# A change to a kernel

A Trainium2 kernel in Tile. Each change is traced through the code before it is run; then its result is given, and at the end why.

## The inputs

From the reference program:

~~~python
kernel_name = 'mk_seq_postln_d1_jaxref_r8_7f11da'
def setup_inputs(seed: int=0):
    np.random.seed(seed)
    _w = jnp.asarray
    def _L0_attn_setup():
        import jax, jax.numpy as jnp
        import numpy as np
        B, S, E, H = (2, 256, 256, 16)
        D = E // H
        NEG = -1e+30
        def alibi_slopes(n_heads):
            return jnp.asarray(2.0 ** (-8.0 * np.arange(1, n_heads + 1) / n_heads), dtype=jnp.float32)
        key = jax.random.key(seed)
        ks = jax.random.split(key, 5)
        sc = 0.02
        return {'x': jax.random.normal(ks[0], (B, S, E), dtype=jnp.float32), 'Wq': jax.random.normal(ks[1], (E, E), dtype=jnp.float32) * sc, 'Wk': jax.random.normal(ks[2], (E, E), dtype=jnp.float32) * sc, 'Wv': jax.random.normal(ks[3], (E, E), dtype=jnp.float32) * sc, 'Wo': jax.random.normal(ks[4], (E, E), dtype=jnp.float32) * sc, 'bo': jnp.zeros((E,), dtype=jnp.float32)}
    _L0_attn_in = _L0_attn_setup()
    def _L0_ffn_setup():
        import jax, jax.numpy as jnp
        import numpy as np
        H = 256
        E = 64
        I = 64
        SI = 64
        TOP_K = 8
        B, T = (2, 64)
        key = jax.random.key(seed)
        ks = jax.random.split(key, 8)
        s = 0.02
        return {'h': jax.random.normal(ks[0], (B, T, H), jnp.float32), 'gate_w': jax.random.normal(ks[1], (E, H), jnp.float32) * s, 'gu_w': jax.random.normal(ks[2], (E, 2 * I, H), jnp.float32) * s, 'dp_w': jax.random.normal(ks[3], (E, H, I), jnp.float32) * s, 'sh_gate_w': jax.random.normal(ks[4], (SI, H), jnp.float32) * s, 'sh_up_w': jax.random.normal(ks[5], (SI, H), jnp.float32) * s, 'sh_down_w': jax.random.normal(ks[6], (H, SI), jnp.float32) * s, 'sh_gate1_w': jax.random.normal(ks[7], (1, H), jnp.float32) * s}
    _L0_ffn_in = _L0_ffn_setup()
    _d = {'L0_attn_x': _L0_attn_in['x'], 'L0_attn_Wq': _L0_attn_in['Wq'], 'L0_attn_Wk': _L0_attn_in['Wk'], 'L0_attn_Wv': _L0_attn_in['Wv'], 'L0_attn_Wo': _L0_attn_in['Wo'], 'L0_attn_bo': _L0_attn_in['bo'], 'L0_ffn_gate_w': _L0_ffn_in['gate_w'], 'L0_ffn_gu_w': _L0_ffn_in['gu_w'], 'L0_ffn_dp_w': _L0_ffn_in['dp_w'], 'L0_ffn_sh_gate_w': _L0_ffn_in['sh_gate_w'], 'L0_ffn_sh_up_w': _L0_ffn_in['sh_up_w'], 'L0_ffn_sh_down_w': _L0_ffn_in['sh_down_w'], 'L0_ffn_sh_gate1_w': _L0_ffn_in['sh_gate1_w']}
    _x0 = _d['L0_attn_x']
    _d['L0_attn_x'] = jax.random.normal(jax.random.fold_in(jax.random.key(seed), 1), (4, 512, 256), dtype=_x0.dtype)
    del _x0
    return _d
~~~

## The kernel

This version passes the check below. Parts that the changes do not touch are left out, as marked.

~~~python
from contextlib import ExitStack
import concourse.bass as bass
import concourse.tile as tile
from concourse import mybir
from concourse.masks import make_identity
from concourse._compat import with_exitstack
FP = mybir.dt.float32
I32 = mybir.dt.int32
BF = mybir.dt.bfloat16
AF = mybir.ActivationFunctionType
ALU = mybir.AluOpType
AX = mybir.AxisListType
P = 128
HEADS, HD = 16, 16
TOP = 8
NEG = -1.0e30
BIG = 3.0e38
EPS = 1.0e-5
LIMIT = 1.0e30
AFTER = mybir.DependencyInfo(mybir.DependencyClass.Sync, mybir.DependencyReason.DATA)
SLOTS = 112
QUAD = 4
MOVE = 4
LAG = 2
LATER = 4
def slope(h):
    return 2.0 ** (-8.0 * (h + 1) / HEADS)
@with_exitstack
def general_path(
    ctx: ExitStack,
    tc: tile.TileContext,
    x, wq, wk, wv, wo, bo, qscale, gate, gu, dp, shgu, shdp, out,
):
    nc = tc.nc
    B, S, E = x.shape
    NT = S // P
    KC = E // P
    NE = gate.shape[2] - 1
    NP = NE // 2
    GUC = 4
    DPC = 8
    const = ctx.enter_context(tc.tile_pool(name="g_const", bufs=1))
    wpool = ctx.enter_context(tc.tile_pool(name="g_wpool", bufs=1))
    xpool = ctx.enter_context(tc.tile_pool(name="g_xpool", bufs=3))
    apool = ctx.enter_context(tc.tile_pool(name="g_apool", bufs=1))
    tpool = ctx.enter_context(tc.tile_pool(name="g_tpool", bufs=2))
    ppool = ctx.enter_context(tc.tile_pool(name="g_ppool", bufs=2))
    small = ctx.enter_context(tc.tile_pool(name="g_small", bufs=4))
    mpool = ctx.enter_context(tc.tile_pool(name="g_mpool", bufs=3))
    dram = ctx.enter_context(tc.tile_pool(name="g_dram", bufs=2, space=bass.MemoryType.DRAM))
    ps_s = ctx.enter_context(tc.tile_pool(name="g_ps_s", bufs=2, space=bass.MemoryType.PSUM))
    ps_a = ctx.enter_context(tc.tile_pool(name="g_ps_a", bufs=2, space=bass.MemoryType.PSUM))
    ps_m = ctx.enter_context(tc.tile_pool(name="g_ps_m", bufs=1, space=bass.MemoryType.PSUM))
    xs = {}
    def load_x(b):
        xs[b] = xpool.tile([P, NT, E], FP, tag="x", name=f"x_{b}")
        nc.sync.dma_start(out=xs[b], in_=x[b].rearrange("(t p) e -> p t e", p=P))
    load_x(0)
    w_sb = {}
    for name, src in (("q", wq), ("k", wk), ("v", wv), ("o", wo)):
        w_sb[name] = wpool.tile([P, KC, E], FP, tag=f"w{name}", name=f"w{name}_sb")
        nc.sync.dma_start(out=w_sb[name], in_=src.rearrange("(c p) n -> p c n", p=P))
    qs = const.tile([P, 4], FP, name="qs")
    nc.sync.dma_start(out=qs, in_=qscale)
    bo_b = const.tile([P, E], FP, name="bo_b")
    nc.sync.dma_start(out=bo_b, in_=bo.to_broadcast([P, E]))
    gate_sb = wpool.tile([P, KC, NE + 1], FP, name="gate_sb")
    nc.sync.dma_start(out=gate_sb, in_=gate)
    gu_sb, dp_sb = [], []
    for c in range(NP // GUC):
        g_t = wpool.tile([P, GUC, KC, 2, P], FP, tag=f"gu{c}", name=f"gu_sb{c}")
        nc.sync.dma_start(out=g_t, in_=gu[:, c * GUC : (c + 1) * GUC])
        gu_sb.append(g_t)
        if c % (DPC // GUC) == 0:
            d = c * GUC // DPC
            d_t = wpool.tile([P, DPC, E], FP, tag=f"dp{d}", name=f"dp_sb{d}")
            nc.sync.dma_start(out=d_t, in_=dp[:, d * DPC : (d + 1) * DPC])
            dp_sb.append(d_t)
    shgu_sb = wpool.tile([P, KC, 2, 64], FP, name="shgu_sb")
    nc.sync.dma_start(out=shgu_sb, in_=shgu)
    shdp_sb = wpool.tile([64, E], FP, name="shdp_sb")
    nc.sync.dma_start(out=shdp_sb, in_=shdp)
    ident = const.tile([P, P], FP, name="ident")
    make_identity(nc, ident)
    dist = const.tile([P, S], FP, name="dist")
# ... lines 86 to 93 left out
    mhalf = const.tile([P, NT], FP, name="mhalf")
    nc.gpsimd.memset(mhalf, -0.5)
    def transpose_in(src, b, what):
        dst = tpool.tile([P, KC, S], FP, tag=what, name=f"{what}_{b}", bufs=2 if what == "x1T" else 1)
        for c in range(KC):
            pt = ps_a.tile([P, S], FP, tag="a", name=f"pt_{what}_{b}_{c}")
            for t in range(NT):
                nc.tensor.transpose(pt[:, t * P : (t + 1) * P], src[:, t, c * P : (c + 1) * P], ident)
            nc.scalar.copy(dst[:, c, :], pt)
        return dst
    def layernorm(r, b, n):
        st = small.tile([P, NT, 6], FP, tag="st", name=f"st{n}_{b}")
        mv = small.tile([P, NT, 2], FP, tag="mv", name=f"mv{n}_{b}")
# ... lines 107 to 109 left out
        ve = small.tile([P, NT], FP, tag="ve", name=f"ve{n}_{b}")
        nc.vector.tensor_scalar(ve, mv[:, :, 1], EPS, None, ALU.add)
        rstd = small.tile([P, NT], FP, tag="rstd", name=f"rstd{n}_{b}")
# ... lines 113 to 118 left out
    def attention(b):
# ... lines 120 to 124 left out
        qT = apool.tile([P, KC, 2, S], FP, tag="qT", name=f"qT_{b}")
        kT = apool.tile([P, KC, S], FP, tag="kT", name=f"kT_{b}")
        for c in range(KC):
            pq = ps_a.tile([P, S], FP, tag="a", name=f"pq_{b}_{c}")
# ... lines 129 to 137 left out
            pk = ps_a.tile([P, S], FP, tag="a", name=f"pk_{b}_{c}")
# ... lines 139 to 145 left out
        va = apool.tile([P, NT, HEADS, HD + 1], FP, tag="va", name=f"va_{b}")
        nc.gpsimd.memset(va[:, :, :, HD : HD + 1], 1.0)
        for t2 in range(0, NT, 2):
            pv = ps_a.tile([P, 2, E], FP, tag="a", name=f"pv_{b}_{t2}")
# ... lines 150 to 161 left out
        cx = apool.tile([P, NT, E], FP, tag="cx", name=f"cx_{b}")
        def scores(c, par, rr, t):
            w = (t + 1) * P
            pr = ppool.tile([P, 2, S], FP, tag="pr", name=f"pr_{b}_{c}_{par}_{rr}_{t}", bufs=3)
            nm = small.tile([P, 2], FP, tag="nm", name=f"nm_{b}_{c}_{par}_{rr}_{t}")
            sc = []
            for j in range(2):
                r0 = 32 * (rr + j)
                s_ps = ps_s.tile([P, S], FP, tag="s", name=f"s_{b}_{c}_{par}_{rr}_{t}_{j}")
# ... lines 171 to 186 left out
        def context(c, par, rr, t, pr):
            w = (t + 1) * P
            prT = ppool.tile([P, 2, S], FP, tag="prT", name=f"prT_{b}_{c}_{par}_{rr}_{t}")
            for j in range(2):
                pt = ps_a.tile([P, S], FP, tag="a", name=f"pt_{b}_{c}_{par}_{rr}_{t}_{j}")
                for kb in range(t + 1):
                    nc.tensor.transpose(
                        pt[:, kb * P : (kb + 1) * P], pr[:, j, kb * P : (kb + 1) * P], ident
                    )
                nc.scalar.copy(prT[:, j, :w], pt[:, :w])
            av = ps_a.tile([P, 2, HD + 1], FP, tag="a", name=f"av_{b}_{c}_{par}_{rr}_{t}")
            for j in range(2):
                h = 8 * c + 2 * (rr + j) + par
                for kb in range(t + 1):
                    nc.tensor.matmul(
                        av[:, j, :], prT[:, j, kb * P : (kb + 1) * P], va[:, kb, h, :],
                        start=(kb == 0), stop=(kb == t),
                    )
            rs = small.tile([P, 2, 1], FP, tag="rs", name=f"rs_{b}_{c}_{par}_{rr}_{t}")
            nc.vector.reciprocal(rs, av[:, :, HD : HD + 1])
            heads = cx[:, t, :].rearrange("p (c r q d) -> p c q r d", c=KC, r=4, q=2, d=HD)
            nc.vector.tensor_tensor(
                heads[:, c, par, rr : rr + 2, :], av[:, :, 0:HD], rs.to_broadcast([P, 2, HD]), ALU.mult
            )
        before = None
# ... lines 212 to 223 left out
        for t2 in range(0, NT, 2):
            po = ps_a.tile([P, 2, E], FP, tag="a", name=f"po_{b}_{t2}")
# ... lines 226 to 235 left out
        pl = ps_a.tile([P, NT, NE + 1], FP, tag="a", name=f"pl_{b}")
# ... lines 237 to 242 left out
        lg = apool.tile([P, NT, NE + 1], FP, tag="lg", name=f"lg_{b}")
        nc.vector.tensor_copy(lg, pl)
        m8 = small.tile([P, NT, TOP], FP, tag="m8", name=f"m8_{b}")
        rest = apool.tile([P, NT, NE], FP, tag="rest", name=f"rest_{b}")
        nmx = small.tile([P, NT], FP, tag="nmx", name=f"nmx_{b}")
        wt = apool.tile([P, NT, NE + 1], FP, tag="wt", name=f"wt_{b}")
# ... lines 249 to 259 left out
        sm = small.tile([P, NT], FP, tag="sm", name=f"sm_{b}")
# ... lines 261 to 269 left out
        pw = ps_a.tile([P, S], FP, tag="a", name=f"pw_{b}")
        for t in range(NT):
            nc.tensor.transpose(pw[: NE + 1, t * P : (t + 1) * P], wt[:, t, :], ident)
        wT = apool.tile([NE + 1, S], FP, tag="wT", name=f"wT_{b}")
        nc.scalar.copy(wT, pw[: NE + 1, :])
        wd = dram.tile([NE + 1, S], FP, tag="wd", name=f"wd_{b}")
# ... lines 276 to 278 left out
    def moe(b):
        x1, x1T, wd = routed.pop(b)
        acc = [ps_m.tile([P, 2, E], FP, tag=f"acc{i}", name=f"acc_{b}_{i}") for i in range(NT // 2)]
        def broadcast(p):
            wb = mpool.tile([P, S], FP, tag="wb", name=f"wb_{b}_{p}", bufs=4)
            for e in range(2 if p < NP else 1):
                nc.sync.dma_start(
                    out=wb[64 * e : 64 * e + 64, :],
                    in_=wd[2 * p + e : 2 * p + e + 1, :].to_broadcast([64, S]),
                )
            return wb
        def up(p, wb):
            m = P if p < NP else 64
            gp = ps_m.tile([P, S], FP, tag="g", name=f"g_{b}_{p}")
            uq = ps_m.tile([P, S], FP, tag="u", name=f"u_{b}_{p}")
            for which, dst in ((0, gp), (1, uq)):
                for kc in range(KC):
                    w = gu_sb[p // GUC][:, p % GUC, kc, which, :] if p < NP else shgu_sb[:, kc, which, :]
                    nc.tensor.matmul(dst[:m, :], w, x1T[:, kc, :], start=(kc == 0), stop=(kc == KC - 1))
            a = mpool.tile([P, S], FP, tag="ma", name=f"ma_{b}_{p}")
            v = mpool.tile([P, S], FP, tag="mv", name=f"mvu_{b}_{p}", bufs=2)
            nc.scalar.activation(a[:m, :], gp[:m, :], AF.Tanh, scale=0.5)
            nc.vector.scalar_tensor_tensor(a[:m, :], a[:m, :], 1.0, gp[:m, :], ALU.add, ALU.mult)
            nc.vector.tensor_tensor(v[:m, :], uq[:m, :], wb[:m, :], ALU.mult)
            nc.vector.tensor_tensor(a[:m, :], a[:m, :], v[:m, :], ALU.mult)
            return a
        def down(p, a):
            m = P if p < NP else 64
            w = dp_sb[p // DPC][:, p % DPC, :] if p < NP else shdp_sb
            for t in range(NT):
                nc.tensor.matmul(
                    acc[t // 2][:, t % 2, :], a[:m, t * P : (t + 1) * P], w,
                    start=(p == 0 and t % 2 == 0), stop=(p == NP), skip_group_check=True,
                )
# ... lines 313 to 327 left out
    for _ in attention(0):
# ... lines 329 to 332 left out
        for p, _ in enumerate(moe(b)):
            while n < (p + 1) * 40 // 31 and next(beside, beside) is not beside:
                n += 1
        for _ in beside:
# ... lines 337 to 354 left out
):
    nc = tc.nc
    fast = ctx.enter_context(ExitStack())
    B, S, E = x.shape
    NT = S // P
    KC = E // P
    NE = gate.shape[2] - 1
    NP = NE // 2
    GUC = 4
    NQ = NE // QUAD
    ROWS = SLOTS * NE
    const = fast.enter_context(tc.tile_pool(name="const", bufs=1))
    wpool = fast.enter_context(tc.tile_pool(name="wpool", bufs=1))
    xpool = fast.enter_context(tc.tile_pool(name="xpool", bufs=1))
    rpool = fast.enter_context(tc.tile_pool(name="rpool", bufs=1))
    small = fast.enter_context(tc.tile_pool(name="small", bufs=3))
    mpool = fast.enter_context(tc.tile_pool(name="mpool", bufs=2))
    dram = fast.enter_context(tc.tile_pool(name="dram", bufs=1, space=bass.MemoryType.DRAM))
    ps_a = fast.enter_context(tc.tile_pool(name="ps_a", bufs=2, space=bass.MemoryType.PSUM))
    ps_m = fast.enter_context(tc.tile_pool(name="ps_m", bufs=1, space=bass.MemoryType.PSUM))
    early = fast.enter_context(ExitStack())
    apool = early.enter_context(tc.tile_pool(name="apool", bufs=1))
    xs = {}
    def load_x(b):
        xs[b] = xpool.tile([P, NT, E], FP, tag=f"x{b}", name=f"x_{b}")
        nc.sync.dma_start(out=xs[b], in_=x[b].rearrange("(t p) e -> p t e", p=P))
    load_x(0)
    w_sb = {}
    def load_w(name, src):
        w_sb[name] = apool.tile([P, KC, E], FP, tag=f"w{name}", name=f"w{name}_sb")
        nc.sync.dma_start(out=w_sb[name], in_=src.rearrange("(c p) n -> p c n", p=P))
    load_w("q", wq)
    load_w("k", wk)
    qs = const.tile([P, 4], FP, name="qs")
    nc.sync.dma_start(out=qs, in_=qscale)
    load_w("v", wv)
    bo_b = const.tile([P, E], FP, name="bo_b")
# ... lines 392 to 394 left out
    gate_sb = wpool.tile([P, KC, NE + 1], FP, name="gate_sb")
    nc.sync.dma_start(out=gate_sb, in_=gate)
    shgu_sb = wpool.tile([P, KC, 2, 64], FP, name="shgu_sb")
    nc.sync.dma_start(out=shgu_sb, in_=shgu)
    shdp_sb = wpool.tile([64, E], FP, name="shdp_sb")
    nc.sync.dma_start(out=shdp_sb, in_=shdp)
    rows_in = [dram.tile([ROWS, E], FP, name=f"rows_in{i}") for i in range(3)]
    rows_out = [dram.tile([ROWS, E], FP, name=f"rows_out{i}") for i in range(B)]
    zero = mpool.tile([SLOTS, QUAD, E], FP, tag="xq", name="zero", bufs=3)
    nc.vector.memset(zero, 0.0)
    def clear(i):
        for q in range(NQ):
            nc.sync.dma_start(
                out=rows_in[i].rearrange("(s e) h -> s e h", e=NE)[:, q * QUAD : (q + 1) * QUAD, :], in_=zero
            )
    clear(0)
    load_x(2)
    gu_sb = []
    for c in range(NP // GUC):
        g_t = wpool.tile([P, GUC, KC, 2, P], FP, tag=f"gu{c}", name=f"gu_sb{c}")
# ... lines 415 to 419 left out
    ident = const.tile([P, P], FP, name="ident")
    make_identity(nc, ident)
    own = const.tile([P, 2], FP, name="own")
    nc.vector.tensor_scalar(own, qs[:, 0:2], 0.0, None, ALU.not_equal)
    pos = const.tile([P, NT], FP, name="pos")
# ... lines 425 to 428 left out
    decay = const.tile([P, NT, HEADS], FP, name="decay")
# ... lines 430 to 432 left out
    least = const.tile([P, NT, HEADS], FP, name="least")
    nc.vector.tensor_scalar(least, decay, 1.0, None, ALU.max)
    keep = const.tile([P, P], FP, name="keep")
# ... lines 436 to 439 left out
    fine = const.tile([P, NT, 4, 1], FP, name="fine")
    nc.gpsimd.memset(fine, 1.0)
    fits = const.tile([P, NT], FP, name="fits")
    nc.gpsimd.memset(fits, 1.0)
    ones = const.tile([P, P], BF, name="ones")
    nc.gpsimd.memset(ones, 1.0)
    before = const.tile([P, P], BF, name="before")
# ... lines 447 to 449 left out
    number = const.tile([P, NE], FP, name="number")
# ... lines 451 to 453 left out
    va = apool.tile([P, NT, HEADS, 2 * HD], FP, name="va")
    nc.gpsimd.memset(va, 0.0)
    nc.vector.tensor_copy(va[:, :, :, HD], decay)
    def transpose_in(src, b, what, pool, tag):
        dst = pool.tile([P, KC, S], FP, tag=tag, name=f"{what}_{b}")
        pt = ps_a.tile([P, KC, S], FP, tag="a", name=f"pt_{what}_{b}")
        for c in range(KC):
            for t in range(NT):
                nc.tensor.transpose(pt[:, c, t * P : (t + 1) * P], src[:, t, c * P : (c + 1) * P], ident)
        nc.scalar.copy(dst[:, 0, :], pt[:, 0, :])
        nc.vector.tensor_copy(dst[:, 1, :], pt[:, 1, :])
        return dst
    def layernorm(r, name):
        n = r.shape[1]
        st = small.tile([P, n, 6], FP, tag=f"st{n}", name=f"st_{name}")
        mv = small.tile([P, n, 2], FP, tag=f"mv{n}", name=f"mv_{name}")
# ... lines 470 to 473 left out
        ve = small.tile([P, n], FP, tag=f"ve{n}", name=f"ve_{name}")
        nc.vector.tensor_scalar(ve, mv[:, :, 1], EPS, None, ALU.add)
        rstd = small.tile([P, n], FP, tag=f"rstd{n}", name=f"rstd_{name}")
        step = small.tile([P, n], FP, tag=f"step{n}", name=f"step_{name}")
        nc.vector.tensor_scalar(rstd.bitcast(I32), ve.bitcast(I32), 1, None, ALU.arith_shift_right)
        nc.vector.tensor_scalar(
            rstd.bitcast(I32), rstd.bitcast(I32), -1.0, float(0x5F3759DF), ALU.mult, ALU.add
        )
        for _ in range(3):
# ... lines 483 to 489 left out
    def attention(b, alone):
# ... lines 491 to 493 left out
        qT = apool.tile([P, KC, 2, S], FP, tag="qT", name=f"qT_{b}")
        kT = apool.tile([P, KC, S], FP, tag="kT", name=f"kT_{b}")
        for c in range(KC):
            ps = ps_a.tile([P, 2, S], FP, tag="a", name=f"pqk_{b}_{c}")
            for i, n in enumerate("qk"):
                for kc in range(KC):
                    nc.tensor.matmul(
                        ps[:, i, :], w_sb[n][:, kc, c * P : (c + 1) * P], xT[:, kc, :],
                        start=(kc == 0), stop=(kc == KC - 1),
                    )
            for par in range(2):
                nc.vector.tensor_scalar(qT[:, c, par, :], ps[:, 0, :], own[:, par : par + 1], None, ALU.mult)
            nc.scalar.copy(kT[:, c, :], ps[:, 1, :])
            yield
        pv = ps_a.tile([P, NT, HEADS, HD], FP, tag="a", name=f"pv_{b}")
        for t in range(NT):
            for kc in range(KC):
                nc.tensor.matmul(
                    pv[:, t], xT[:, kc, t * P : (t + 1) * P], w_sb["v"][:, kc, :],
                    start=(kc == 0), stop=(kc == KC - 1),
                )
        for t in range(NT):
            nc.vector.tensor_tensor(
                va[:, t, :, 0:HD], pv[:, t], decay[:, t, :, None].to_broadcast([P, HEADS, HD]), ALU.mult
            )
        nc.gpsimd.tensor_tensor(xb, xb, bo_b[:, None, :].to_broadcast([P, NT, E]), ALU.add)
        yield
        cx = apool.tile([P, NT, E], FP, tag="xT", name=f"cx_{b}")
        probs = {}
        def exps(c, par, kb):
            w = S - kb * P
            pr = apool.tile([P, 4, w], FP, tag=f"pr{kb}", name=f"pr_{b}_{c}_{par}_{kb}")
            probs[c, par, kb] = pr
            for r2 in range(0, 4, 2):
                s_ps = ps_a.tile([P, 2, S], FP, tag="a", name=f"sT_{b}_{c}_{par}_{kb}_{r2}")
                for r in range(2):
                    rows = slice(32 * (r2 + r), 32 * (r2 + r) + 32)
                    nc.tensor.matmul(
                        s_ps[:, r, :w], kT[rows, c, kb * P : (kb + 1) * P], qT[rows, c, par, kb * P :],
                        start=True, stop=True,
                    )
                nc.scalar.activation(pr[:, r2 : r2 + 2, :], s_ps[:, :, :w], AF.Exp, scale=1.0 / HD**0.5)
            nc.vector.tensor_tensor(
                pr[:, :, 0:P], pr[:, :, 0:P], keep[:, None, :].to_broadcast([P, 4, P]), ALU.mult
            )
        def context(c, par, kb, av):
            pr = probs.pop((c, par, kb))
            for r in range(4):
                nc.tensor.matmul(
                    av[32 * r : 32 * r + 32, kb * P :], va[:, kb, 8 * c + 2 * r + par, :], pr[:, r, :],
                    start=(kb == 0), stop=(kb == NT - 1), skip_group_check=True,
                )
        def normalize(c, par, avs, pt):
            for t in range(NT):
                nc.tensor.transpose(pt[:, t * P : (t + 1) * P], avs[:, t * P : (t + 1) * P], ident)
            pt = pt.rearrange("p (t r d) -> p t r d", t=NT, r=4)
            rs = small.tile([P, NT, 4, 1], FP, tag="rs", name=f"rs_{b}_{c}_{par}")
            rel = small.tile([P, NT, 4, 1], FP, tag="rel", name=f"rel_{b}_{c}_{par}")
            nc.vector.reciprocal(rs, pt[:, :, :, HD : HD + 1])
            heads = cx.rearrange("p t (c r q d) -> p c q t r d", c=KC, r=4, q=2, d=HD)
            nc.vector.tensor_tensor(
                heads[:, c, par], pt[:, :, :, 0:HD], rs.to_broadcast([P, NT, 4, HD]), ALU.mult
            )
            bound = least.rearrange("p t (c r q) -> p c q t r", c=KC, r=4, q=2)
            nc.vector.tensor_tensor(rel[:, :, :, 0], rs[:, :, :, 0], bound[:, c, par], ALU.mult)
            nc.vector.scalar_tensor_tensor(fine, rs, 1.0 / LIMIT, fine, ALU.is_ge, ALU.mult)
            nc.vector.scalar_tensor_tensor(fine, rel, LIMIT, fine, ALU.is_le, ALU.mult)
        def sums(c, par, ps):
            avs = apool.tile([P, S], FP, tag="avs", name=f"avs_{b}_{c}_{par}")
            nc.scalar.copy(avs, ps)
            return avs
        groups = [(c, par) for c in range(KC) for par in range(2)]
        old = ready = None
        for m, new in enumerate(groups + [None]):
            if m < alone or m == alone == len(groups):
                if old:
                    av = ps_m.tile([P, (1 + m % 2) * S], FP, tag="y" if m % 2 else "gu", name=f"av_{b}_{m}")[:, 0:S]
                for kb in range(NT):
                    if old:
                        context(*old, kb, av)
                    if old and kb == NT - 1:
                        sets = sums(*old, av)
                    if new:
                        exps(*new, kb)
                    if kb == 0 and ready:
                        normalize(*ready, ps_m.tile([P, S], FP, tag="x", name=f"pt_c_{b}_{m}"))
                        ready = None
                    if new:
                        yield
                if old:
                    ready = (*old, sets)
                if not new:
                    yield
            else:
                if old:
                    av = ps_a.tile([P, 2, S], FP, tag="a", name=f"av_{b}_{m}")[:, 0, :]
                    for kb in range(NT):
                        context(*old, kb, av)
                    if ready:
                        normalize(*ready, ps_a.tile([P, 2, S], FP, tag="a", name=f"pt_c_{b}_{m}")[:, 1, :])
                    ready = (*old, sums(*old, av))
                    yield
                if new:
                    exps(*new, 0)
                    yield
                if ready and new:
                    normalize(*ready, ps_a.tile([P, 2, S], FP, tag="a", name=f"pt_d_{b}_{m}")[:, 0, :])
                    ready = None
                    yield
                for kb in range(1, NT):
                    if new:
                        exps(*new, kb)
                        yield
            old = new
        normalize(*ready, ps_a.tile([P, 2, S], FP, tag="a", name=f"pt_c_{b}")[:, 0, :])
        yield
        cxT = transpose_in(cx, b, "cxT", apool, "kT")
        yield
        po = ps_a.tile([P, NT, E], FP, tag="a", name=f"po_{b}")
        for t in range(NT):
            for kc in range(KC):
                nc.tensor.matmul(
                    po[:, t, :], cxT[:, kc, t * P : (t + 1) * P], w_sb["o"][:, kc, :],
                    start=(kc == 0), stop=(kc == KC - 1),
# ... lines 618 to 622 left out
    def route(b):
# ... lines 624 to 629 left out
        pl = ps_a.tile([P, NT, NE + 1], FP, tag="a", name=f"pl_{b}")
        for t in range(NT):
            for kc in range(KC):
                nc.tensor.matmul(
                    pl[:, t, :], x1T[:, kc, t * P : (t + 1) * P], gate_sb[:, kc, :],
                    start=(kc == 0), stop=(kc == KC - 1),
                )
        lg = rpool.tile([P, NT, NE + 1], FP, tag="lg", name=f"lg_{b}")
        nc.vector.tensor_copy(lg, pl)
        yield
        m8 = small.tile([P, NT, TOP], FP, tag="m8", name=f"m8_{b}")
        rest = rpool.tile([P, NT, NE], FP, tag="rest", name=f"rest_{b}")
# ... lines 642 to 646 left out
        chosen = rpool.tile([P, NT, NE], BF, tag="chosen", name=f"chosen_{b}")
        nc.vector.tensor_tensor(chosen, rest, lg[:, :, 0:NE], ALU.not_equal)
        yield
        slot = ps_a.tile([P, NT, NE], FP, tag="a", name=f"slot_{b}")
        nc.tensor.matmul(slot, before, chosen, start=True, stop=False, skip_group_check=True)
        for t in range(NT - 1):
            nc.tensor.matmul(
                slot[:, t + 1 :, :], ones, chosen[:, t : t + 1, :].to_broadcast([P, NT - 1 - t, NE]),
                start=False, stop=(t == NT - 2), skip_group_check=True,
            )
        row = rpool.tile([P, NT, NE], FP, tag="row", name=f"row_{b}")
# ... lines 658 to 661 left out
        r8 = small.tile([P, NT, TOP], FP, tag="r8", name=f"r8_{b}", bufs=4)
# ... lines 663 to 667 left out
        sig = small.tile([P, NT, 1], FP, tag="sig", name=f"sig_{b}", bufs=4)
        nc.scalar.activation(sig, lg[:, :, NE : NE + 1], AF.Tanh, scale=0.5)
        nc.vector.tensor_scalar(sig, sig, 0.25, 0.25, ALU.mult, ALU.add)
        half = ps_a.tile([64, 2, S], FP, tag="a", name=f"sh_{b}")
        for which in range(2):
# ... lines 673 to 676 left out
        sa = rpool.tile([64, S], FP, tag="sa", name=f"sa_{b}", bufs=3)
# ... lines 678 to 680 left out
        nmx = small.tile([P, NT], FP, tag="nmx", name=f"nmx_{b}")
# ... lines 682 to 690 left out
    def weights(b):
        row, rest, r8 = routed[b][0:3]
        w8 = small.tile([P, NT, TOP], FP, tag="w8", name=f"w8_{b}", bufs=4)
        weighted[b] = w8
        for t in range(NT):
            pick = rpool.tile([P, TOP, NE], FP, tag="pick", name=f"pick_{b}_{t}")
# ... lines 697 to 702 left out
        sm = small.tile([P, NT, 1], FP, tag="sm", name=f"sm_{b}")
# ... lines 704 to 708 left out
    def rows_of(b, t, k, what, last):
        at = small.tile([P, MOVE], I32, tag="at", name=f"at_{what}_{b}_{t}_{k}", bufs=6)
        nc.vector.tensor_scalar(at, routed[b][2][:, t, k : k + MOVE], 1.0, last, ALU.subtract, ALU.min)
        return at
    scattered = {}
    def dispatch(b):
        scattered[b] = []
        for t, k in moves:
            at = rows_of(b, t, k, "in", 2.0 * ROWS)
            for j in range(MOVE):
                i = nc.gpsimd.indirect_dma_start(
                    out=rows_in[b % 3], out_offset=bass.IndirectOffsetOnAxis(ap=at[:, j : j + 1], axis=0),
                    in_=xs[b][:, t, :], in_offset=None, bounds_check=ROWS - 1, oob_is_err=False,
                ).ins
                tc.declare_no_dep(i, group=f"rows_{b}", reason="distinct rows")
                tc.add_to_no_dep_group(f"rows_{b}", i)
                scattered[b].append(i)
            yield
    def experts(alone):
        steps = [(b, q) for b in range(B) for q in range(NQ)]
        def load(n):
            b, q = steps[n]
            xq = mpool.tile([SLOTS, QUAD, E], FP, tag="xq", name=f"xq_{b}_{q}", bufs=3)
            src = rows_in[b % 3].rearrange("(s e) h -> s e h", e=NE)
            i = nc.sync.dma_start(out=xq, in_=src[:, q * QUAD : (q + 1) * QUAD, :]).ins
            for m in scattered[b]:
                tc.add_manual_dep(i, m.name, AFTER)
            return xq
        def load_down(n):
            b, q = steps[n]
            if late:
                return late["dp"][:, 2 * q : 2 * q + 2, :]
            dq = mpool.tile([P, QUAD // 2, E], FP, tag="dq", name=f"dq_{b}_{q}", bufs=3)
            nc.sync.dma_start(out=dq, in_=dp[:, 2 * q : 2 * q + 2, :])
            return dq
        def transposes(n, j, xq):
            b, q = steps[n]
            if b >= alone and j:
                ps = ps_a.tile([P, 2, S], FP, tag="a", name=f"px_{b}_{q}_{j}")[:, 0, 0 : 4 * SLOTS]
            else:
                ps = ps_m.tile([P, 4 * SLOTS], FP, tag="x", name=f"px_{b}_{q}_{j}")
            ps = ps.rearrange("p (e c s) -> p e c s", e=2, c=KC)
            for e in range(2):
                for c in range(KC):
                    nc.tensor.transpose(
                        ps[:, e, c, :], xq[:, 2 * j + e, c * P : (c + 1) * P], ident[:SLOTS, :SLOTS]
                    )
            xt = mpool.tile([P, 2, KC, SLOTS], FP, tag=f"xt{j}", name=f"xt_{b}_{q}_{j}")
            if j == 0:
                nc.scalar.copy(xt, ps)
            else:
                nc.vector.tensor_copy(xt, ps)
            return xt
        def up(n, j, xt, gu_ps):
            p = 2 * steps[n][1] + j
            for which in range(2):
                for kc in range(KC):
                    for e in range(2):
                        nc.tensor.matmul(
                            gu_ps[64 * e : 64 * e + 64, j, which, :],
                            gu_sb[p // GUC][:, p % GUC, kc, which, 64 * e : 64 * e + 64], xt[:, e, kc, :],
                            start=(kc == 0), stop=(kc == KC - 1), skip_group_check=True,
                        )
        def gated(n, gu_ps):
            a = mpool.tile([P, 2, SLOTS], FP, tag="ma", name="ma_{}_{}".format(*steps[n]))
            nc.scalar.activation(a, gu_ps[:, :, 0, :], AF.Tanh, scale=0.5)
            nc.vector.scalar_tensor_tensor(a, a, 1.0, gu_ps[:, :, 0, :], ALU.add, ALU.mult)
            nc.vector.tensor_tensor(a, gu_ps[:, :, 1, :], a, ALU.mult)
            return a
        def down(n, a, dq):
            b, q = steps[n]
            ys = ps_m.tile([SLOTS, 2, 2, E], FP, tag="y", name=f"y_{b}_{q}")
            for j in range(2):
                for e in range(2):
                    nc.tensor.matmul(
                        ys[:, e, j, :], a[64 * e : 64 * e + 64, j, :], dq[64 * e : 64 * e + 64, j, :],
                        start=True, stop=True,
                    )
            yq = mpool.tile([SLOTS, 2, 2, E], FP, tag="yq", name=f"yq_{b}_{q}")
            nc.scalar.copy(yq.rearrange("s j e h -> s e j h"), ys)
            dst = rows_out[b].rearrange("(s e) h -> s e h", e=NE)
            nc.scalar.dma_start(
                out=dst[:, q * QUAD : (q + 1) * QUAD, :], in_=yq.rearrange("s j e h -> s (j e) h")
            )
        def shared(b):
            sa, sig = routed[b][3:5]
            sd = ps_a.tile([P, NT, E], FP, tag="a", name=f"sd_{b}")
            for t in range(NT):
                nc.tensor.matmul(sd[:, t, :], sa[:, t * P : (t + 1) * P], shdp_sb, start=True, stop=True)
            for t in range(NT):
                nc.vector.scalar_tensor_tensor(
                    xs[b][:, t, :], sd[:, t, :], sig[:, t, :], xs[b][:, t, :], ALU.mult, ALU.add
                )
        rows = {n: load(n) for n in range(3)}
        wd = {n: load_down(n) for n in range(2)}
        yield
        xts = [transposes(0, j, rows[0]) for j in range(2)]
        behind = None
        for n, (b, q) in enumerate(steps):
            if n + 3 < len(steps):
                rows[n + 3] = load(n + 3)
            if b >= alone and q % 2:
                gu_ps = ps_a.tile([P, 2, S], FP, tag="a", name=f"gu_{b}_{q}")[:, 0, 0 : 4 * SLOTS]
            else:
                gu_ps = ps_m.tile([P, 4 * SLOTS], FP, tag="gu", name=f"gu_{b}_{q}")
            gu_ps = gu_ps.rearrange("p (j w s) -> p j w s", j=2, w=2)
            nxt = []
            for j in range(2):
                up(n, j, xts[j], gu_ps)
                if j == 1:
                    a = gated(n, gu_ps)
                if n + 1 < len(steps):
                    nxt.append(transposes(n + 1, j, rows[n + 1]))
                if j == 1:
                    if behind is not None:
                        down(*behind)
                    behind = (n, a, wd.pop(n))
                    if n + 2 < len(steps):
                        wd[n + 2] = load_down(n + 2)
                yield
            xts = nxt
            rows.pop(n)
            if q == 2:
                shared(b)
                yield
        down(*behind)
        yield
    def combine(b):
        acc, w8 = xs[b], weighted.pop(b)
        got = {}
        pool, lag = (late["pool"], LATER) if late else (mpool, LAG)
        for n in range(len(moves) + lag):
            if n < len(moves):
                t, k = moves[n]
                at = rows_of(b, t, k, "out", ROWS - 1.0)
                g = pool.tile([P, MOVE, E], FP, tag="got", name=f"got_{b}_{t}_{k}", bufs=lag + 1)
                for j in range(MOVE):
                    nc.gpsimd.indirect_dma_start(
                        out=g[:, j, :], out_offset=None, in_=rows_out[b],
                        in_offset=bass.IndirectOffsetOnAxis(ap=at[:, j : j + 1], axis=0),
                        bounds_check=ROWS - 1, oob_is_err=False,
                    )
                got[n] = g
            if n >= lag:
                t, k = moves[n - lag]
                g = got.pop(n - lag)
                for j in range(MOVE):
                    nc.vector.scalar_tensor_tensor(
                        acc[:, t, :], g[:, j, :], w8[:, t, k + j : k + j + 1], acc[:, t, :], ALU.mult, ALU.add
                    )
                if t % 2 and k + MOVE == TOP:
                    yield
                    part = slice(t - 1, t + 1)
                    layernorm(acc[:, part, :], f"2_{b}_{t}")
                    nc.sync.dma_start(
# ... lines 864 to 866 left out
    def out_of_range():
        row = const.tile([P, 1], FP, name="row")
        nc.vector.tensor_reduce(row, fine, AX.XYZ, ALU.min)
        nc.vector.tensor_reduce(fits[:, 0:1], fits, AX.X, ALU.min)
        good = const.tile([P, 1], BF, name="good")
        nc.vector.tensor_tensor(good, row, fits[:, 0:1], ALU.mult)
        count = ps_a.tile([P, 2, S], FP, tag="a", name="count")[:, 0, :]
        nc.tensor.matmul(count[0:1, 0:1], good, ones[:, 0:1], start=True, stop=True)
        flag = const.tile([1, 1], mybir.dt.int32, name="flag")
        nc.vector.tensor_scalar(flag, count[0:1, 0:1], P - 0.5, None, ALU.is_lt)
        return nc.values_load(flag, min_val=0, max_val=1)
    def weave(*parts):
        steps = []
        for m, (n, lo, hi, g) in enumerate(parts):
            steps += [(lo + (i + 0.5) / n * (hi - lo), m, g) for i in range(n)]
        for _, _, g in sorted(steps, key=lambda s: s[:2]):
            next(g, None)
        for *_, g in parts:
            for _ in g:
                pass
    def turn():
        early.close()
        late["pool"] = fast.enter_context(tc.tile_pool(name="late", bufs=1))
        late["dp"] = late["pool"].tile([P, NP, E], FP, name="dp_sb")
        for c in range(0, NP, 2 * GUC):
            nc.sync.dma_start(out=late["dp"][:, c : c + 2 * GUC, :], in_=dp[:, c : c + 2 * GUC, :])
        yield
    def check_range():
        late["again"] = out_of_range()
        yield
    attn = [attention(b, n) for b, n in enumerate((NT, NT, 1, 0))]
    find, weigh, send, back = ([f(b) for b in range(B)] for f in (route, weights, dispatch, combine))
    work = experts(2)
    A, R, W, D, F, C = 24, 7, 5, 8, 33, 10 + 2
    with tc.manual_schedule():
        weave(
            (A, 0, 56, attn[0]),
            (A, 56, 110, attn[1]), (R, 56, 80, find[0]), (D, 82, 122, send[0]), (W, 84, 110, weigh[0]),
            (12, 110, 137, attn[2]), (R, 110, 136, find[1]), (D, 138, 182, send[1]), (W, 140, 175, weigh[1]),
            (18, 137, 225, attn[2]), (R, 225, 260, find[2]), (D, 262, 307, send[2]), (W, 264, 300, weigh[2]),
            (30, 228, 325, attn[3]), (R, 325, 362, find[3]), (D, 364, 408, send[3]), (W, 366, 395, weigh[3]),
            (1, 363, 364, turn()), (1, 520, 521, check_range()),
            (1, 128, 130, work), (F, 137, 255, work), (F, 255, 375, work), (F, 375, 450, work),
            (F + 1, 450, 525, work),
            (C, 308, 360, back[0]), (C + 2, 409, 452, back[1]), (C + 2, 458, 523, back[2]), (C + 2, 530, 590, back[3]),
# ... lines 912 to 914 left out
    with tc.If(again > 0):
        general_path(
            tc, x, wq, wk, wv, wo, bo, qscale, gate, gu, dp, shgu, shdp, out
        )
def kernel(**inputs):
# ... lines 920 to 924 left out
    def layout(a):
        return _np.ascontiguousarray(a)
    x = _np.asarray(inputs["L0_attn_x"])
    b, s, e = x.shape
# ... lines 929 to 932 left out
    ne, i2, _ = gu_w.shape
    i = i2 // 2
    kc = e // P
    qscale = _np.zeros((kc, 8, HD, 2), _np.float32)
    for h in range(HEADS):
        qscale[h // 8, h % 8, :, h % 2] = 1.0 / slope(h)
    gate = _np.concatenate([gate_w, gate1_w], axis=0)
    shgu = _np.stack([_np.asarray(inputs["L0_ffn_sh_gate_w"]), _np.asarray(inputs["L0_ffn_sh_up_w"])])
    arrays = {
# ... lines 942 to 948 left out
        "gate": layout(gate.reshape(ne + 1, kc, P).transpose(2, 1, 0)),
        "gu": layout(
            gu_w.reshape(ne // 2, 2, 2, i, kc, P).transpose(5, 0, 4, 2, 1, 3).reshape(P, ne // 2, kc, 2, 2 * i)
        ),
# ... lines 953 to 957 left out
    args = [
        nc.dram_tensor(f"in_{n}_dram", a.shape, _mybir.dt.from_np(a.dtype), kind="ExternalInput").ap()
        for n, a in arrays.items()
    ]
    args.append(nc.dram_tensor("out_0_dram", x.shape, _mybir.dt.float32, kind="ExternalOutput").ap())
# ... lines 963 to 967 left out
~~~

## The check

Each version is built for the chip and then run in the instruction-level simulator with its race detector on. The run must end, and the outputs must be finite and agree with the reference within bounds. A version can fail by a data race, a semaphore race, a deadlock, NaN or inf, wrong values, a read of memory that it has not written, or a refusal by the build. The simulator fills memory that was never written with NaN and refuses most reads of bytes that still belong to an earlier tile. Tile gives a tile its slot at its first write; tiles of one tag take their slots in the order in which the code first writes them, while other ready work may be reordered; a deadlock over slots is found when the kernel is built. The race detector takes semaphore waits and drains, with what follows from them, as order. Queue order serves between TensorE's matmuls and transposes, except in the row-tile case below; on another engine it does not order a compute instruction's write after an earlier compute instruction's read, whatever the distance. It also counts as data races, when nothing orders them, two engines on one PSUM bank and 32-partition quadrant, reads included; two matmuls from different row tiles of one tiling mode into one bank and quadrant; and two Pool instructions in which different Q7 cores both read or both write the same 16 partitions, the cores being counted from each operand's start partition. A wait on an engine's compute instruction covers its earlier compute instructions. Most reads of SBUF or PSUM bytes last written under another tensor's name are refused, padding included.

## Change 1, to the kernel above

~~~diff
--- before.py
+++ after.py
@@ -18,7 +18,7 @@
 EPS = 1.0e-5
 LIMIT = 1.0e30
 AFTER = mybir.DependencyInfo(mybir.DependencyClass.Sync, mybir.DependencyReason.DATA)
-SLOTS = 112
+SLOTS = 104
 QUAD = 4
 MOVE = 4
 LAG = 2
@@ -520,19 +520,25 @@
         yield
         cx = apool.tile([P, NT, E], FP, tag="xT", name=f"cx_{b}")
         probs = {}
-        def exps(c, par, kb):
+        def pair(name, apart):
+            turns[0] += 1
+            if apart and turns[0] % 3 == 0:
+                return ps_m.tile([P, 2, S], FP, tag="y", name=name)
+            return ps_a.tile([P, 2, S], FP, tag="a", name=name)
+        turns = [0]
+        def exps(c, par, kb, apart=False):
             w = S - kb * P
             pr = apool.tile([P, 4, w], FP, tag=f"pr{kb}", name=f"pr_{b}_{c}_{par}_{kb}")
             probs[c, par, kb] = pr
-            for r2 in range(0, 4, 2):
-                s_ps = ps_a.tile([P, 2, S], FP, tag="a", name=f"sT_{b}_{c}_{par}_{kb}_{r2}")
-                for r in range(2):
-                    rows = slice(32 * (r2 + r), 32 * (r2 + r) + 32)
-                    nc.tensor.matmul(
-                        s_ps[:, r, :w], kT[rows, c, kb * P : (kb + 1) * P], qT[rows, c, par, kb * P :],
-                        start=True, stop=True,
-                    )
-                nc.scalar.activation(pr[:, r2 : r2 + 2, :], s_ps[:, :, :w], AF.Exp, scale=1.0 / HD**0.5)
+            s_ps = [pair(f"sT_{b}_{c}_{par}_{kb}_{i}", apart) for i in range(2)]
+            for r in range(4):
+                rows = slice(32 * r, 32 * r + 32)
+                nc.tensor.matmul(
+                    s_ps[r // 2][:, r % 2, :w], kT[rows, c, kb * P : (kb + 1) * P], qT[rows, c, par, kb * P :],
+                    start=True, stop=True,
+                )
+            for i in range(2):
+                nc.scalar.activation(pr[:, 2 * i : 2 * i + 2, :], s_ps[i][:, :, :w], AF.Exp, scale=1.0 / HD**0.5)
             nc.vector.tensor_tensor(
                 pr[:, :, 0:P], pr[:, :, 0:P], keep[:, None, :].to_broadcast([P, 4, P]), ALU.mult
             )
@@ -543,6 +549,11 @@
                     av[32 * r : 32 * r + 32, kb * P :], va[:, kb, 8 * c + 2 * r + par, :], pr[:, r, :],
                     start=(kb == 0), stop=(kb == NT - 1), skip_group_check=True,
                 )
+        def context_all(c, par, tag, m):
+            av = ps_m.tile([P, S], FP, tag=tag, name=f"av_{b}_{m}")
+            for kb in range(NT):
+                context(c, par, kb, av)
+            return av
         def normalize(c, par, avs, pt):
             for t in range(NT):
                 nc.tensor.transpose(pt[:, t * P : (t + 1) * P], avs[:, t * P : (t + 1) * P], ident)
@@ -566,38 +577,24 @@
         old = ready = None
         for m, new in enumerate(groups + [None]):
             if m < alone or m == alone == len(groups):
-                if old:
-                    av = ps_m.tile([P, (1 + m % 2) * S], FP, tag="y" if m % 2 else "gu", name=f"av_{b}_{m}")[:, 0:S]
-                for kb in range(NT):
-                    if old:
-                        context(*old, kb, av)
-                    if old and kb == NT - 1:
-                        sets = sums(*old, av)
+                for kb in range(NT if new else 1):
                     if new:
-                        exps(*new, kb)
-                    if kb == 0 and ready:
+                        exps(*new, kb, True)
+                    if old and kb == (1 if new else 0):
+                        ready = (*old, sums(*old, context_all(*old, "gu", m)))
+                    if new and kb == 2 and ready:
                         normalize(*ready, ps_m.tile([P, S], FP, tag="x", name=f"pt_c_{b}_{m}"))
                         ready = None
-                    if new:
-                        yield
-                if old:
-                    ready = (*old, sets)
-                if not new:
                     yield
             else:
                 if old:
-                    av = ps_a.tile([P, 2, S], FP, tag="a", name=f"av_{b}_{m}")[:, 0, :]
-                    for kb in range(NT):
-                        context(*old, kb, av)
-                    if ready:
-                        normalize(*ready, ps_a.tile([P, 2, S], FP, tag="a", name=f"pt_c_{b}_{m}")[:, 1, :])
-                    ready = (*old, sums(*old, av))
+                    ready = (*old, sums(*old, context_all(*old, "x", m)))
                     yield
                 if new:
                     exps(*new, 0)
                     yield
                 if ready and new:
-                    normalize(*ready, ps_a.tile([P, 2, S], FP, tag="a", name=f"pt_d_{b}_{m}")[:, 0, :])
+                    normalize(*ready, ps_m.tile([P, S], FP, tag="x", name=f"pt_c_{b}_{m}"))
                     ready = None
                     yield
                 for kb in range(1, NT):
@@ -605,7 +602,7 @@
                         exps(*new, kb)
                         yield
             old = new
-        normalize(*ready, ps_a.tile([P, 2, S], FP, tag="a", name=f"pt_c_{b}")[:, 0, :])
+        normalize(*ready, ps_m.tile([P, S], FP, tag="x", name=f"pt_c_{b}"))
         yield
         cxT = transpose_in(cx, b, "cxT", apool, "kT")
         yield
@@ -741,34 +738,33 @@
             dq = mpool.tile([P, QUAD // 2, E], FP, tag="dq", name=f"dq_{b}_{q}", bufs=3)
             nc.sync.dma_start(out=dq, in_=dp[:, 2 * q : 2 * q + 2, :])
             return dq
-        def transposes(n, j, xq):
+        def transposes(n, xq):
             b, q = steps[n]
-            if b >= alone and j:
-                ps = ps_a.tile([P, 2, S], FP, tag="a", name=f"px_{b}_{q}_{j}")[:, 0, 0 : 4 * SLOTS]
-            else:
-                ps = ps_m.tile([P, 4 * SLOTS], FP, tag="x", name=f"px_{b}_{q}_{j}")
-            ps = ps.rearrange("p (e c s) -> p e c s", e=2, c=KC)
-            for e in range(2):
-                for c in range(KC):
-                    nc.tensor.transpose(
-                        ps[:, e, c, :], xq[:, 2 * j + e, c * P : (c + 1) * P], ident[:SLOTS, :SLOTS]
-                    )
-            xt = mpool.tile([P, 2, KC, SLOTS], FP, tag=f"xt{j}", name=f"xt_{b}_{q}_{j}")
-            if j == 0:
-                nc.scalar.copy(xt, ps)
-            else:
-                nc.vector.tensor_copy(xt, ps)
+            ps = ps_a.tile([P, 2, S], FP, tag="a", name=f"px_{b}_{q}")[:, :, 0 : 4 * SLOTS]
+            ps = ps.rearrange("p j (e c s) -> p j e c s", e=2, c=KC)
+            xt = mpool.tile([P, 2, 2, KC, SLOTS], FP, tag="xt", name=f"xt_{b}_{q}")
+            for j in range(2):
+                for e in range(2):
+                    for c in range(KC):
+                        for i in range(0, P, 64):
+                            nc.tensor.transpose(
+                                ps[i : i + 64, j, e, c, :], xq[:, 2 * j + e, c * P + i : c * P + i + 64],
+                                ident[:SLOTS, :SLOTS],
+                            )
+            nc.scalar.copy(xt[:, 0], ps[:, 0])
+            nc.vector.tensor_copy(xt[:, 1], ps[:, 1])
             return xt
-        def up(n, j, xt, gu_ps):
-            p = 2 * steps[n][1] + j
-            for which in range(2):
-                for kc in range(KC):
-                    for e in range(2):
-                        nc.tensor.matmul(
-                            gu_ps[64 * e : 64 * e + 64, j, which, :],
-                            gu_sb[p // GUC][:, p % GUC, kc, which, 64 * e : 64 * e + 64], xt[:, e, kc, :],
-                            start=(kc == 0), stop=(kc == KC - 1), skip_group_check=True,
-                        )
+        def up(n, xt, gu_ps):
+            for j in range(2):
+                p = 2 * steps[n][1] + j
+                for which in range(2):
+                    for kc in range(KC):
+                        for e in range(2):
+                            nc.tensor.matmul(
+                                gu_ps[64 * e : 64 * e + 64, j, which, :],
+                                gu_sb[p // GUC][:, p % GUC, kc, which, 64 * e : 64 * e + 64], xt[:, j, e, kc, :],
+                                start=(kc == 0), stop=(kc == KC - 1), skip_group_check=True,
+                            )
         def gated(n, gu_ps):
             a = mpool.tile([P, 2, SLOTS], FP, tag="ma", name="ma_{}_{}".format(*steps[n]))
             nc.scalar.activation(a, gu_ps[:, :, 0, :], AF.Tanh, scale=0.5)
@@ -802,32 +798,25 @@
         rows = {n: load(n) for n in range(3)}
         wd = {n: load_down(n) for n in range(2)}
         yield
-        xts = [transposes(0, j, rows[0]) for j in range(2)]
+        xt = transposes(0, rows[0])
         behind = None
         for n, (b, q) in enumerate(steps):
             if n + 3 < len(steps):
                 rows[n + 3] = load(n + 3)
-            if b >= alone and q % 2:
-                gu_ps = ps_a.tile([P, 2, S], FP, tag="a", name=f"gu_{b}_{q}")[:, 0, 0 : 4 * SLOTS]
-            else:
-                gu_ps = ps_m.tile([P, 4 * SLOTS], FP, tag="gu", name=f"gu_{b}_{q}")
+            gu_ps = ps_m.tile([P, 4 * SLOTS], FP, tag="x" if b >= alone and q % 2 else "gu", name=f"gu_{b}_{q}")
             gu_ps = gu_ps.rearrange("p (j w s) -> p j w s", j=2, w=2)
-            nxt = []
-            for j in range(2):
-                up(n, j, xts[j], gu_ps)
-                if j == 1:
-                    a = gated(n, gu_ps)
-                if n + 1 < len(steps):
-                    nxt.append(transposes(n + 1, j, rows[n + 1]))
-                if j == 1:
-                    if behind is not None:
-                        down(*behind)
-                    behind = (n, a, wd.pop(n))
-                    if n + 2 < len(steps):
-                        wd[n + 2] = load_down(n + 2)
-                yield
-            xts = nxt
+            up(n, xt, gu_ps)
+            a = gated(n, gu_ps)
+            if n + 1 < len(steps):
+                xt = transposes(n + 1, rows[n + 1])
             rows.pop(n)
+            yield
+            if behind is not None:
+                down(*behind)
+            behind = (n, a, wd.pop(n))
+            if n + 2 < len(steps):
+                wd[n + 2] = load_down(n + 2)
+            yield
             if q == 2:
                 shared(b)
                 yield
@@ -900,15 +889,15 @@
     A, R, W, D, F, C = 24, 7, 5, 8, 33, 10 + 2
     with tc.manual_schedule():
         weave(
-            (A, 0, 56, attn[0]),
-            (A, 56, 110, attn[1]), (R, 56, 80, find[0]), (D, 82, 122, send[0]), (W, 84, 110, weigh[0]),
-            (12, 110, 137, attn[2]), (R, 110, 136, find[1]), (D, 138, 182, send[1]), (W, 140, 175, weigh[1]),
-            (18, 137, 225, attn[2]), (R, 225, 260, find[2]), (D, 262, 307, send[2]), (W, 264, 300, weigh[2]),
-            (30, 228, 325, attn[3]), (R, 325, 362, find[3]), (D, 364, 408, send[3]), (W, 366, 395, weigh[3]),
-            (1, 363, 364, turn()), (1, 520, 521, check_range()),
-            (1, 128, 130, work), (F, 137, 255, work), (F, 255, 375, work), (F, 375, 450, work),
-            (F + 1, 450, 525, work),
-            (C, 308, 360, back[0]), (C + 2, 409, 452, back[1]), (C + 2, 458, 523, back[2]), (C + 2, 530, 590, back[3]),
+            (A, 0, 52, attn[0]),
+            (A, 52, 104, attn[1]), (R, 52, 80, find[0]), (D, 80, 122, send[0]), (W, 84, 110, weigh[0]),
+            (12, 104, 128, attn[2]), (R, 104, 130, find[1]), (D, 132, 176, send[1]), (W, 136, 170, weigh[1]),
+            (18, 128, 205, attn[2]), (R, 205, 235, find[2]), (D, 236, 280, send[2]), (W, 240, 275, weigh[2]),
+            (30, 207, 295, attn[3]), (R, 295, 326, find[3]), (D, 328, 372, send[3]), (W, 332, 362, weigh[3]),
+            (1, 327, 328, turn()), (1, 450, 451, check_range()),
+            (1, 118, 120, work), (F, 128, 228, work), (F, 228, 322, work), (F, 322, 385, work),
+            (F + 1, 385, 448, work),
+            (C, 281, 327, back[0]), (C + 2, 373, 416, back[1]), (C + 2, 417, 462, back[2]), (C + 2, 463, 505, back[3]),
         )
         again = late["again"]
     fast.close()
~~~

### Trace

1. Hunks in order.
 - `SLOTS` 112 → 104: `ROWS`, `zero`, `xq`, `ys`, `yq`, `ma`, `xt` shrink.
 - `exps`: scores pairs come from `pair`, tag `a` (ps_a, 2 slots of 2 banks) or every third from tag `y` (ps_m, 1 slot); four row-tile matmuls, then two activations.
 - `context_all`: `av` in tag `gu` or `x`, all four `kb` in one block.
 - Group loop: in the `alone` branch `context` moves behind the new group's `exps` of `kb` 0 and 1; `normalize` moves to `kb == 2`.
 - `transposes`: both `j` in one ps_a pair, 64-row outputs, one `xt` tag.
 - `up` takes both `j`; the experts' loop has one block for up/gated/transposes and one for down.
 - `weave`: new times.

2. PSUM total. ps_a: 2 × 2 banks = 4. ps_m: `x` 1, `gu` 1, `y` 2 (2·2·256·4 = 4096 bytes, and `[P, 2, S]` is also 4096). Sum 8 banks, which is all there are.

3. Can the four score matmuls from different row tiles meet in one bank? The outputs are `s_ps[r // 2][:, r % 2, :w]`: r = 0, 1 are two banks of one tile, r = 2, 3 two banks of another live tile. Four distinct banks, so the Trainium skill's PSUM rule on row tiles is kept.

4. Transposes. Input `xq[:, 2j+e, cP+i : cP+i+64]` is [104, 64]; identity [104, 104]; output [64, 104] at partitions 0 or 64. For j=1, e=1, c=1 the columns end at 416 ≤ 512, in bank j. Both column tiles use K=104 from partition 0, so they share a row tile and write different quadrants. ScalarE reads bank 0 and VectorE bank 1 after all 16 transposes. All 128 partitions of `xt` are covered by i = 0 and 64. Closed by `ps[i : i + 64, j, e, c, :]`.

5. `up` accumulation. Per quadrant pair the order is kc=0 start, kc=1 accumulate, then the next `which`. A later `first_mm` clears bits only after the earlier group is finished. In `context`, kb=0 covers all 512 columns with start, and kb=1..3 add onto columns `kb*P:` whose bits are set. Both hold.

6. Ring depths in `experts`. `xq` bufs=3: load(n+3) follows transposes(n), made in step n-1. `xt` has 2 slots, with up(n) before transposes(n+1). `ma` has 2: a(n) while a(n-1) waits for down. `dq` 3: load_down(n+2) after down(n-1). Each new tile comes behind the last reader of the one it displaces.

7. Is the same true of `pr{kb}` in `attention`? `apool` has `bufs=1`, and `pr = apool.tile([P, 4, w], FP, tag=f"pr{kb}", ...)` gives no count of its own, so one slot per kb. The removed code ran `context(*old, kb, av)` before `exps(*new, kb)`: old pr0 was read, then new pr0 written, and so on.
 The new branch, b=0 with alone=4, m=1:
 - kb=0: `exps(*new, 0, True)`: matmuls into two pairs, then activation into new `pr0`. Old `pr0` still awaits its reader, since `context_all` comes only at `kb == (1 if new else 0)`.
 - kb=1: `exps(*new, 1, True)` comes first in the body, then `context_all(*old, "gu", m)`.
 So the first write of new `pr0` needs a slot that is freed only by PE matmuls written later.

8. Could PE get to those matmuls anyway? m=0 made 8 pairs, so `turns` is 8. At m=1: turn 9 → `y`, 10 → `a`, 11 → `a`, 12 → `y`. Turn 12 (kb=1, i=1) needs the one `y` slot, held by turn 9 until `nc.scalar.activation(pr[:, 0:2, :], s_ps[0]...)` of kb=0. That activation waits for old `pr0`'s release; the release waits for `context_all`; in the written PE order that is behind turn 12's matmuls. The cycle is turn-12 scores → y slot → exp of kb=0 → pr0 slot → context → turn-12 scores. With PE in program order it cannot move.

9. Does reordering dissolve it? A free scheduler could lift the ready context matmuls over the blocked scores: `av` needs only `gu`, and old pr0..pr3 are complete. But all of it stands in `with tc.manual_schedule():`, with the order made by hand in `weave`. If that keeps the written order, the cycle is certain; how it treats a blocked instruction is not printed. Every other ring checked in step 6 is consistent with written order.

10. Other branch. m ≥ alone: `context_all(*old, "x", m)` comes before `exps(*new, 0)`, so pr slots are free there. `avs` (1 slot): at m the previous `ready` was normalized at kb==2 of m-1 or after `exps(*new, 0)`. At m=4 with `new` None the single trip kb=0 does the context, and the normalize follows the loop. No trouble.

11. `weave` times. Does each `load` see all scatters in `scattered[b]`? moves has 8 entries: C = 10+2 matches 8 + LAG 2, and D = 8. For b=0 the last dispatch step lies at 80 + 7.5/8·42 = 119.375. The first `work` step, `(1, 118, 120, work)`, lies at 119 and runs `rows = {n: load(n) for n in range(3)}`. So three loads (experts 0 to 11) come before the last scatter (t=3, k=4..7) and get no dependency on it: `for m in scattered[b]` sees seven moves. Previously these were 129 and 119.5. Those rows would be read as they stood before the scatter. This is a second fault; with weights scaled 0.02 its size in the output is small beside the residual, and whether it exceeds the bounds cannot be settled here.

12. Later batches: load(48) is at about 322 + 27.5/33·63 = 374.5, after the last send[3] at 369.25. Loads for b=1 (about 211) and b=2 (about 306) follow 173 and 277. `turn` at 327.5 is after attn[3] ends at 295. back[0] at 281 follows down of n=15 near 232; back[3] at 463 follows 448. These are in order.

13. Weighing. The slot cycle at m=1 of the first attention is met at build time, before any value is computed; it depends on written order being kept. The early load for batch 0 gives, if the build goes through, dropped contributions that are perhaps too small to fail. The forecast is a deadlock over the `pr0` and `y` slots.

Verdict before the run: it deadlocks (chance of passing: 17 in 100).

### Result

The version deadlocked.

~~~text
DeadlockException: Deadlock detected!
Tile pr_0_0_1_0_315 (needed by I-322, InstActivation from kernel.py::541) is waiting for a slot of tag 'pr0' of pool 'apool' (bufs=1); all of that tag's slots are held by pr_0_0_0_0_275.
Tile sT_0_0_1_1_1_327 (needed by I-330, InstMatmult from kernel.py::536) is waiting for a slot of tag 'y' of pool 'ps_m' (bufs=1); all of that tag's slots are held by sT_0_0_1_0_0_316.
If the tiles on a line above must be live at the same time, raise bufs= for their tag or give some of them another tag.
  line 952, in kernel: with _tile.TileContext(nc) as tc:
~~~

## Why change 1 failed

Another version passed the same check. Against the failing version:

~~~diff
--- before.py
+++ after.py
@@ -549,8 +549,8 @@
                     av[32 * r : 32 * r + 32, kb * P :], va[:, kb, 8 * c + 2 * r + par, :], pr[:, r, :],
                     start=(kb == 0), stop=(kb == NT - 1), skip_group_check=True,
                 )
-        def context_all(c, par, tag, m):
-            av = ps_m.tile([P, S], FP, tag=tag, name=f"av_{b}_{m}")
+        def context_all(c, par, m):
+            av = ps_m.tile([P, S], FP, tag="x", name=f"av_{b}_{m}")
             for kb in range(NT):
                 context(c, par, kb, av)
             return av
@@ -578,17 +578,22 @@
         for m, new in enumerate(groups + [None]):
             if m < alone or m == alone == len(groups):
                 for kb in range(NT if new else 1):
+                    if old and kb == 0:
+                        av = ps_m.tile([P, S], FP, tag="gu", name=f"av_{b}_{m}")
+                    if old and (kb == 0 or kb == 2):
+                        for i in (kb, kb + 1) if new else range(NT):
+                            context(*old, i, av)
+                    if old and kb == (2 if new else 0):
+                        ready = (*old, sums(*old, av))
                     if new:
                         exps(*new, kb, True)
-                    if old and kb == (1 if new else 0):
-                        ready = (*old, sums(*old, context_all(*old, "gu", m)))
-                    if new and kb == 2 and ready:
+                    if new and kb == 3 and ready:
                         normalize(*ready, ps_m.tile([P, S], FP, tag="x", name=f"pt_c_{b}_{m}"))
                         ready = None
                     yield
             else:
                 if old:
-                    ready = (*old, sums(*old, context_all(*old, "x", m)))
+                    ready = (*old, sums(*old, context_all(*old, m)))
                     yield
                 if new:
                     exps(*new, 0)
@@ -746,11 +751,9 @@
             for j in range(2):
                 for e in range(2):
                     for c in range(KC):
-                        for i in range(0, P, 64):
-                            nc.tensor.transpose(
-                                ps[i : i + 64, j, e, c, :], xq[:, 2 * j + e, c * P + i : c * P + i + 64],
-                                ident[:SLOTS, :SLOTS],
-                            )
+                        nc.tensor.transpose(
+                            ps[:, j, e, c, :], xq[:, 2 * j + e, c * P : (c + 1) * P], ident[:SLOTS, :SLOTS]
+                        )
             nc.scalar.copy(xt[:, 0], ps[:, 0])
             nc.vector.tensor_copy(xt[:, 1], ps[:, 1])
             return xt
~~~

The rule comes from the message and the description of the check: `apool` has `bufs=1` and `pr` passes no count, so each `pr{kb}` tag has one slot. A new tile waits until the old tile's readers have finished.

`attention(0, NT)` at m=1 writes `exps(*new, 0, True)`, then `exps(*new, 1, True)`, and only then `context_all(*old, "gu", m)`. The first exp (I-322) needs `pr0`, held by `pr_0_0_0_0`, whose reader is the later `context`. `pair` made 8 tiles at m=0. Turn 9, `sT_0_0_1_0_0`, takes the only `y` slot, and turn 12, `sT_0_0_1_1_1`, wants it (I-330). Turn 9's tile is freed only by I-322. The context matmuls stand behind I-330 in the hand-made order, so the cycle closes.

The earlier kernel was protected by `context(*old, kb, av)` ahead of `exps(*new, kb)`. The use of `y` for scores is not the fault in itself: the passing version keeps it. The repair restores that protection with `if old and (kb == 0 or kb == 2):` and `for i in (kb, kb + 1) if new else range(NT):`. Old `pr0` and `pr1` are read before exps 0 and 1, and `pr2` and `pr3` before exps 2 and 3. This removes the cycle and does not merely silence the check.

On a chip. The build stops while the instructions are being ordered, so no program exists and nothing reaches a chip.

The trace in hindsight. The forecast was right. Steps 7 and 8 decided it: one slot per `pr{kb}`, then turn 9 and turn 12 on `y`, exactly the tiles named. Step 9 left open whether `tc.manual_schedule()` keeps the written order; the message shows the context matmuls were not lifted over the blocked scores.

Step 11's second fault stands in the passing version too, as no hunk touches `weave`: loads at 119, last scatter at 119.375. The count of eight moves rests on `moves`, which is not printed, and on `D` = 8. Since that version passed, the check evidently does not catch whatever contributions are lost. Their size is not run.

To carry over. When a software pipeline under a manual schedule moves a consumer behind the next producer, list every single-slot tag that the producer writes. Then check that the old tile's reader is written before the first instruction on its own engine that must wait for that slot, including waits through a second shared tag such as a PSUM slot.
